# A change to a kernel

A Trainium2 kernel in raw Bass. Each change is traced through the code before it is run; then its result is given, and at the end why.

## The kernel

This version passes the check below.

~~~python
from contextlib import ExitStack
import concourse.bass as bass
from concourse import mybir
ALU = mybir.AluOpType
ACT = mybir.ActivationFunctionType
F32 = mybir.dt.float32
F32R = mybir.dt.float32r
AX_X = mybir.AxisListType.X
P = 128
EPS = 1e-5
PATCH, STRIDE = 16, 8
HEADS = 8
TOPK = 42
TAKEN = -2.0
def audio_tower(nc, x, tok_W, tok_b, w_qkv, w_out, b_out, w1, b1, w2, b2, router_w, router_b, out):
    B, T, D = x.shape
    E, _, H = w1.shape
    N = out.shape[1]
    M = N + 1
    HD = D // HEADS
    SCALE = float(HD) ** -0.5
    PAIRS = B // 2
    PN, PM = 2 * N, 2 * M
    TOK = B * N
    GP = 4
    GROUPS = PAIRS // GP
    GN = GP * PN
    TILES = TOK // P
    RT = -(-GN // P)
    rt_cols = [min(k * P, GN - P) for k in range(RT)]
    assert D == P and TOK % P == 0 and H == 2 * P and E * 2 == P and PATCH == 2 * STRIDE
    BLK = 512
    blocks = [(s, min(BLK, TOK - s)) for s in range(0, TOK, BLK)]
    NB = len(blocks)
    NG = NB // 2
    chunks = [(blocks[2 * c][0], blocks[2 * c][1] + blocks[2 * c + 1][1]) for c in range(NG)]
    HALVES = 2 * E
    DROP = E - TOPK
    ROUNDS = -(-DROP // 8)
    LASTDROP = DROP - 8 * (ROUNDS - 1)
    comb_dram = nc.dram_tensor("comb_scratch", (E, TOK), F32).ap()
    with ExitStack() as ctx:
        def sb(name, shape, dt=F32):
            return ctx.enter_context(nc.sbuf_tensor(name, shape, dt))
        def sem(name):
            return ctx.enter_context(nc.semaphore(name))
        ps = ctx.enter_context(nc.psum_tensor("ps", [P, 8, BLK], F32))
        ident = sb("ident", [P, P])
        ones_mean = sb("ones_mean", [P, P])
        ones_row = sb("ones_row", [1, P])
        centring = sb("centring", [P, P])
        eps_cols = sb("eps_cols", [P, GP])
        ones_sq = sb("ones_sq", [P, P])
        head_mask = sb("head_mask", [P, HEADS])
        parity_mask = sb("parity_mask", [PN, 2, HD])
        W_raw = sb("W_raw", [P, D * PATCH])
        bias_cols = sb("bias_cols", [P, 2])
        wqkv_sb = sb("wqkv_sb", [P, 3 * D])
        wout_sb = sb("wout_sb", [P, D])
        rw_sb = sb("rw_sb", [P, E])
        rb_sb = sb("rb_sb", [1, E])
        b1_raw = sb("b1_raw", [P, P])
        b1T = sb("b1T", [P, HALVES])
        b2_sb = sb("b2_sb", [E, D])
        b1_col = sb("b1_col", [P, 4, 1])
        zeros2 = sb("zeros2", [P, 4])
        pool_tick = sb("pool_tick", [P, 1])
        hT = sb("hT", [P, TOK])
        xn = sb("xn", [P, TOK])[:, :]
        combT_sb = sb("combT_sb", [E, TOK])
        inv = sb("inv", [P, 2, GP])
        minus_half = sb("minus_half", [P, GP])
        dve_tick = sb("dve_tick", [P, 1])
        q_st = sb("q_st", [P, 2, 2, 64])
        x_st = sb("x_st", [P, 2, 2, 2, N])
        gbuf = sb("gbuf", [P, 2, TOK])
        cbuf = sb("cbuf", [P, 2, TOK])
        SLOT = max(TOK, STRIDE * GP * PM)
        parts_hi = sb("parts_hi", [P, 2 * SLOT], F32R)
        parts_lo = sb("parts_lo", [P, 2 * SLOT], F32R)
        g_hi = parts_hi[:, 0:2 * TOK].rearrange("p (s n) -> p s n", s=2)
        g_lo = parts_lo[:, 0:2 * TOK].rearrange("p (s n) -> p s n", s=2)
        x_hi = sb("x_hi", [P, TOK], F32R)
        x_lo = sb("x_lo", [P, TOK], F32R)
        w_raw = sb("w_raw", [P, 2, 2 * H])
        w_hi = sb("w_hi", [P, 2, 2 * H], F32R)
        w_lo = sb("w_lo", [P, 2, 2 * H], F32R)
        gflat = gbuf[:, :, :].rearrange("p a b -> p (a b)")
        cflat = cbuf[:, :, :].rearrange("p a b -> p (a b)")
        xin = gflat[:, 0:GP * STRIDE * D].rearrange("p (a b) -> p a b", a=GP)
        XTN = STRIDE * GP * PM
        xT_hi = parts_hi[:, 0:2 * XTN].rearrange("p (s r a m) -> p s r a m", s=2, r=STRIDE, a=GP)
        xT_lo = parts_lo[:, 0:2 * XTN].rearrange("p (s r a m) -> p s r a m", s=2, r=STRIDE, a=GP)
        WT_hi = x_hi[:, 0:PATCH * P].rearrange("p (f e) -> p f e", f=PATCH)
        WT_lo = x_lo[:, 0:PATCH * P].rearrange("p (f e) -> p f e", f=PATCH)
        xc, sq, diag = (cflat[:, k * GN:(k + 1) * GN] for k in range(3))
        at = [0]
        def carve(cols):
            at[0] += cols
            return cflat[:, at[0] - cols:at[0]]
        k_blk = carve(4 * HEADS * N).rearrange("p (s b h n) -> p s b h n", s=2, b=2, h=HEADS)
        v_blk = carve(8 * D).rearrange("p (s b d) -> p s b d", s=4, b=2)
        prob = carve(4 * HEADS * N).rearrange("p (s h n) -> p s h n", s=4, h=HEADS)
        pT = carve(8 * P).rearrange("p (s c n) -> p s c n", s=2, c=4)
        assert at[0] <= 2 * TOK
        o_st = gflat[:, 0:2 * PN].rearrange("p (s n) -> p s n", s=2)
        smax = gflat[:, 320:320 + 2 * HEADS].rearrange("p (s h) -> p s h", s=2)
        ssum = gflat[:, 352:352 + 2 * HEADS].rearrange("p (s h) -> p s h", s=2)
        xc2, sq2, diag2 = (gflat[:, TOK + k * GN:TOK + (k + 1) * GN] for k in range(3))
        xg = gflat[:, TOK + 3 * GN:TOK + 4 * GN]
        GW = RT * E
        comb = W_raw[:, 0:GROUPS * GW]
        rflat = sb("rflat", [P, 3 * GW + 12 * RT])
        rp, rs, re = (rflat[:, k * GW:(k + 1) * GW].rearrange("p (t e) -> p t e", e=E) for k in range(3))
        rw = 3 * GW
        rtop = rflat[:, rw:rw + 8 * RT].rearrange("p (t k) -> p t k", k=8)
        rmax, rinv, rneg, rsum = (rflat[:, rw + (8 + k) * RT:rw + (9 + k) * RT] for k in range(4))
        combT = combT_sb[:, :]
        yT = gflat[:, 0:TOK]
        y_st = cflat[:, 0:TOK].rearrange("p (t d) -> p t d", d=D)
        s_const = sem("s_const")
        s_bias = sem("s_bias")
        s_small = sem("s_small")
        s_wraw = sem("s_wraw")
        s_wt = sem("s_wt")
        s_wt_hi = sem("s_wt_hi")
        s_wt_lo = sem("s_wt_lo")
        s_xzero = sem("s_xzero")
        s_xin = [sem(f"s_xin{p}") for p in range(GP)]
        s_xt = sem("s_xt")
        s_xt_hi = sem("s_xt_hi")
        s_xt_lo = sem("s_xt_lo")
        s_tok = sem("s_tok")
        s_tok_out = sem("s_tok_out")
        ln = {k: sem(f"s_ln_{k}") for k in ("xc", "sq", "var", "ve", "inv", "diag", "wide", "xn")}
        at_s = {k: sem(f"s_at_{k}") for k in ("xst", "qk", "q", "k", "vm", "s", "mx", "sub", "exp", "sum", "rec", "p", "t", "pt", "o",
                                              "ost", "pr", "res", "zero")}
        r_s = {k: sem(f"s_r_{k}") for k in ("xh", "xl", "lg", "dve", "sub", "act", "neg", "inv", "ex", "cw", "t", "ct", "b2")}
        s_dram = [sem(f"s_dram{c}") for c in range(3)]
        s_b1t = sem("s_b1t")
        s_b1 = sem("s_b1")
        w_loaded = [sem(f"w_loaded{s}") for s in range(2)]
        c_loaded = [sem(f"c_loaded{s}") for s in range(2)]
        c_first = [[sem(f"c_first{e}{c}") for c in range(3)] for e in range(2)]
        s_acc = sem("s_acc")
        w_split = sem("w_split")
        s_tick = sem("s_tick")
        s_centring = sem("s_centring")
        b1_ready = sem("b1_ready")
        w_hi_done = sem("w_hi_done")
        up_done = sem("up_done")
        gelu_done = sem("gelu_done")
        mul_done = sem("mul_done")
        hi_done = sem("hi_done")
        lo_done = sem("lo_done")
        down_done = sem("down_done")
        s_y = sem("s_y")
        s_yt = sem("s_yt")
        s_yst = sem("s_yst")
        s_out = sem("s_out")
        LAG = 5
        def runs(t, lag):
            return t is None or lag <= t < PAIRS + lag
        def turns(eng, attend, norm, route, finish=lambda i, q, t=None: None):
            for t in range(3 * GP):
                attend(t, t % 4, t)
                if t >= 2 * GP:
                    norm(0, GROUPS, t % 4)
                finish(t, t % 4, t)
            with eng.Fori(3, GROUPS) as j:
                for q in range(4):
                    attend(4 * j + q, q)
                    norm(j - 2, GROUPS + j - 2, q)
                    route(j - 3, q)
                    finish(4 * j + q, q)
            for t in range(PAIRS, PAIRS + 2 * GP):
                attend(t, t % 4, t)
                norm(t // 4 - 2, GROUPS + t // 4 - 2, t % 4)
                route(t // 4 - 3, t % 4)
                finish(t, t % 4, t)
        COMBINED = {PAIRS + 1: (0, 1), PAIRS + 2: (2, 3), PAIRS + 4: (4,), PAIRS + 5: (5,)}
        block = ctx.enter_context(nc.Block())
        OUT_TILES = [(t, min(t + 4, TILES)) for t in range(0, TILES, 4)]
        XT_STEPS = 2 * GP
        EX2 = E // 2 - 1
        @block.sync
        def _(sp):
            nc_ = sp
            nc_.dma_start(W_raw[:, :], tok_W).then_inc(s_wraw, 16)
            sp.wait_ge(s_xzero, 1)
            SPLIT = 32
            def frames(g, p):
                pair = g * GP + p
                rows = x[bass.ds(2 * pair, 2), 0:N * STRIDE, :].rearrange("b (m r) d -> m b (r d)", r=STRIDE)
                sp.dma_start(xin[0:2 * SPLIT, p, :], rows[0:SPLIT, :, :]).then_inc(s_xin[p], 16)
                sp.dma_start(xin[2 * SPLIT:PN, p, :], rows[SPLIT:N, :, :]).then_inc(s_xin[p], 16)
                rest = x[bass.ds(2 * pair, 2), N * STRIDE:T, :].rearrange("b r d -> b (r d)")
                sp.dma_start(xin[PN:PM, p, 0:(T - N * STRIDE) * D], rest).then_inc(s_xin[p], 16)
            for p in range(GP):
                frames(0, p)
            small = [(bias_cols[:, 0:1], tok_b.rearrange("(p a) -> p a", a=1)),
                     (bias_cols[:, 1:2], b_out.rearrange("(p a) -> p a", a=1)),
                     (wqkv_sb[:, :], w_qkv), (wout_sb[:, :], w_out), (rw_sb[:, :], router_w),
                     (rb_sb[:, :], router_b.rearrange("(a e) -> a e", a=1)),
                     (b1_raw[:, :], b1.rearrange("e (j h) -> (e j) h", j=2)), (b2_sb[:, :], b2)]
            for dst, src in small:
                sp.dma_start(dst, src).then_inc(s_small, 16)
            def weights(e, slot):
                sp.dma_start(w_raw[:, slot, 0:H], w1[bass.ds(e, 1), :, :].rearrange("a d h -> d (a h)")).then_inc(w_loaded[slot], 16)
                sp.dma_start(w_raw[:, slot, H:2 * H].rearrange("p (j d) -> p j d", j=2),
                             w2[bass.ds(e, 1), :, :].rearrange("a (j p) d -> p (a j) d", j=2)).then_inc(w_loaded[slot], 16)
            for e in range(2):
                weights(e, e)
            with sp.Fori(1, GROUPS) as g:
                for p in range(GP):
                    sp.wait_ge(s_xt, (g - 1) * XT_STEPS + 2 * p + 2)
                    frames(g, p)
            def combine(e, slot):
                sp.dma_start(cbuf[:, slot, :], comb_dram[bass.ds(e, 1), :].to_broadcast([P, TOK])).then_inc(c_loaded[slot], 16)
            for c, (s, n) in enumerate(chunks):
                sp.wait_ge(r_s["ct"], -(-(s + n) // GN))
                if c == 0:
                    sp.wait_ge(at_s["res"], PAIRS)
                sp.dma_start(comb_dram[:, s:s + n], combT[:, s:s + n]).then_inc(s_dram[c], 16)
                sp.wait_ge(s_dram[c], 16)
                for e in range(2):
                    sp.dma_start(cbuf[:, e, s:s + n], comb_dram[e:e + 1, s:s + n].to_broadcast([P, n])).then_inc(c_first[e][c], 16)
            with sp.Fori(0, EX2) as i:
                for slot in range(2):
                    sp.wait_ge(w_split, 2 * i + slot + 1)
                    weights(2 * i + 2 + slot, slot)
                    sp.wait_ge(mul_done, (2 * i + slot + 1) * 2 * NG)
                    combine(2 * i + 2 + slot, slot)
            rows = out.rearrange("b n d -> (b n) d").rearrange("(t p) d -> p t d", p=P)
            for c, (t0, t1) in enumerate(OUT_TILES):
                sp.wait_ge(s_yst, c + 1)
                sp.dma_start(rows[:, t0:t1, :], y_st[:, t0:t1, :]).then_inc(s_out, 16)
            sp.wait_ge(s_out, 16 * len(OUT_TILES))
        @block.gpsimd
        def _(pool):
            pool.memset(gflat[:, 0:GP * STRIDE * D], 0.0).then_inc(s_xzero, 1)
            pool.memset(pool_tick[:, :], 0.0).then_inc(s_tick, 1)
            pool.memset(ident[:, :], 0.0).then_inc(s_const, 1)
            pool.memset(ones_mean[:, :], 1.0 / D).then_inc(s_const, 1)
            pool.memset(ones_row[:, :], 1.0).then_inc(s_const, 1)
            pool.memset(eps_cols[:, :], EPS).then_inc(s_const, 1)
            pool.memset(minus_half[:, :], -0.5).then_inc(s_const, 1)
            pool.memset(ones_sq[:, :], 1.0).then_inc(s_const, 1)
            pool.memset(head_mask[:, :], 1.0).then_inc(s_const, 1)
            pool.memset(parity_mask[:, :, :], 1.0).then_inc(s_const, 1)
            pool.memset(zeros2[:, :], 0.0).then_inc(s_const, 1)
            pool.wait_ge(s_const, 9)
            pool.affine_select(out=ident[:, :], in_=ident[:, :], compare_op=ALU.not_equal, fill=1.0, base=0,
                               pattern=[[-1, P]], channel_multiplier=1).then_inc(s_const, 1)
            pool.affine_select(out=head_mask[:, :], in_=head_mask[:, :], compare_op=ALU.is_ge, fill=0.0, base=0,
                               pattern=[[-HD, HEADS]], channel_multiplier=1).then_inc(s_const, 1)
            pool.affine_select(out=parity_mask[:, 0, :], in_=parity_mask[:, 0, :], compare_op=ALU.is_ge, fill=0.0,
                               base=N - 1, pattern=[[0, HD]], channel_multiplier=-1).then_inc(s_const, 1)
            pool.affine_select(out=parity_mask[:, 1, :], in_=parity_mask[:, 1, :], compare_op=ALU.is_ge, fill=0.0,
                               base=-N, pattern=[[0, HD]], channel_multiplier=1).then_inc(s_const, 1)
            pool.wait_ge(s_const, 13)
            pool.affine_select(out=head_mask[:, :], in_=head_mask[:, :], compare_op=ALU.is_ge, fill=0.0, base=HD - 1,
                               pattern=[[HD, HEADS]], channel_multiplier=-1).then_inc(s_const, 1)
            pool.wait_ge(s_const, 14)
            def invert(n, a, dg):
                pool.wait_ge(ln["ve"], n + 1)
                pool.tensor_tensor(inv[0:PN, 1, :], inv[0:PN, 0, :], minus_half[0:PN, :], ALU.pow).then_inc(ln["inv"], 1)
                pool.wait_ge(ln["inv"], n + 1)
                pool.tensor_tensor(dg[0:PN, :].rearrange("p (a n) -> p a n", a=GP),
                                   ident[0:PN, 0:PN].rearrange("p (a n) -> p a n", a=1).to_broadcast([PN, GP, PN]),
                                   inv[0:PN, 1, :].rearrange("p (a n) -> p a n", n=1).to_broadcast([PN, GP, PN]),
                                   ALU.mult).then_inc(ln["diag"], 1)
            pool.memset(q_st[:, :, :, :], 0.0).then_inc(at_s["zero"], 1)
            def split(e, slot, use):
                first = isinstance(use, int)
                pool.wait_ge(w_loaded[slot], 32 * (use + 1))
                if not first:
                    pool.wait_ge(s_tick, e - 1)
                    pool.wait_ge(down_done, (e - 1) * 2 * NG)
                    pool.tensor_tensor(pool_tick[:, :], eps_cols[:, 0:1], eps_cols[:, 0:1], ALU.add).then_inc(s_tick, 1)
                pool.tensor_copy(w_hi[:, slot, :], w_raw[:, slot, :]).then_inc(w_hi_done, 1)
                pool.wait_ge(w_hi_done, e + 1)
                pool.tensor_tensor(w_lo[:, slot, :], w_raw[:, slot, :], w_hi[:, slot, :].bitcast(F32),
                                   ALU.subtract).then_inc(w_split, 1)
            for e in range(2):
                split(e, e, 0)
            with pool.Fori(0, GROUPS - 1) as g:
                invert(g, 0, diag)
            def stage(i, s):
                src = xn[:, bass.ds(i * PN, PN)].rearrange("p (n b) -> p b n", b=2)
                for c in range(2):
                    pool.tensor_copy(x_st[:, s, :, c, :], src).then_inc(at_s["xst"], 1)
            pool.wait_ge(ln["xn"], 1)
            for i in range(2):
                stage(i, i)
            invert(GROUPS - 1, 0, diag)
            pool.wait_ge(ln["xn"], GROUPS)
            def attend(i, q, t=None):
                if runs(t, 0) and (t is None or t >= 2):
                    pool.wait_ge(at_s["qk"], i - 1)
                    stage(i, q % 2)
                if runs(t, 3):
                    pool.wait_ge(at_s["rec"], i - 2)
                    s = (q - 3) % 4
                    pool.tensor_tensor(prob[:, s, :, :], prob[:, s, :, :],
                                       ssum[:, s % 2, :].rearrange("p (h a) -> p h a", a=1).to_broadcast([P, HEADS, N]),
                                       ALU.mult).then_inc(at_s["p"], 1)
            def norm(g, n, q):
                if q == 3:
                    invert(n, 1, diag2)
            def route(g, q):
                if q == 1:
                    pool.wait_ge(r_s["xh"], g + 1)
                    cols = bass.ds(g * GN, GN)
                    pool.tensor_tensor(x_lo[:, cols], xg, x_hi[:, cols].bitcast(F32), ALU.subtract).then_inc(r_s["xl"], 1)
            turns(pool, attend, norm, route)
            route(GROUPS - 1, 1)
            with pool.Fori(0, EX2) as i:
                for slot in range(2):
                    split(2 * i + 2 + slot, slot, i + 1)
        @block.tensor
        def _(pe):
            pe.wait_ge(s_const, 14)
            pe.wait_ge(s_wraw, 16)
            Wv = W_raw[:, :].rearrange("e (d f) -> e f d", f=PATCH)
            for f in range(PATCH):
                mm = pe.transpose(ps[:, 4 + f // 4, f % 4 * P:(f % 4 + 1) * P], Wv[:, f, :], ident[:, :])
                if f % 4 == 3:
                    mm.then_inc(s_wt, 1)
            def transpose_frames(g, k, first):
                p, half = k // 2, k % 2
                if half == 0:
                    pe.wait_ge(s_xin[p], 48 * (g + 1))
                if not (first and k < 4):
                    pe.wait_ge(s_xt_lo, g * XT_STEPS + k - 3)
                for c in range(4):
                    r = 4 * half + c
                    mm = pe.transpose(ps[:, k % 4, c * PM:(c + 1) * PM], xin[0:PM, p, r * D:(r + 1) * D],
                                      ident[0:PM, 0:PM])
                mm.then_inc(s_xt, 1)
            def embed(g, f, slot):
                r, s = f % STRIDE, f // STRIDE
                hi = xT_hi[:, slot, r, :, 2 * s:2 * s + PN]
                lo = xT_lo[:, slot, r, :, 2 * s:2 * s + PN]
                o = ps[:, 4 + slot, 0:GN]
                pe.matmul(o, WT_hi[:, f, :], lo, start=(f == 0), stop=False)
                pe.matmul(o, WT_lo[:, f, :], hi, start=False, stop=False)
                mm = pe.matmul(o, WT_hi[:, f, :], hi, start=False, stop=(f == PATCH - 1))
                if f == PATCH - 1:
                    mm.then_inc(s_tok, 1)
            def centre(g, n):
                if not (isinstance(n, int) and n == 0):
                    pe.wait_ge(ln["xn"], n)
                pe.matmul(ps[:, 7, 0:GN], centring[:, :], hT[:, bass.ds(g * GN, GN)],
                          start=True, stop=True).then_inc(ln["xc"], 1)
            def variance(n, squares):
                pe.wait_ge(ln["sq"], n + 1)
                for a in range(GP):
                    mm = pe.matmul(ps[0:PN, 7, GN + 2 * a:GN + 2 * a + 1], squares[:, a * PN:(a + 1) * PN], ones_mean[:, 0:1],
                                   start=True, stop=True)
                mm.then_inc(ln["var"], 1)
            def spread(n, dg):
                pe.wait_ge(ln["diag"], n + 1)
                pe.matmul(ps[:, 7, 0:GN], ones_sq[0:PN, :], dg[0:PN, :], start=True, stop=True).then_inc(ln["wide"], 1)
            def tokens(g, slot, last=False, first=False):
                pe.wait_ge(s_xt_lo, (g + 1) * XT_STEPS)
                for k in range(XT_STEPS):
                    if not last:
                        transpose_frames(g + 1, k, False)
                    for f in range(2 * k, 2 * k + 2):
                        embed(g, f, slot)
                    if k == 0 and not first:
                        pe.wait_ge(s_tok_out, g)
                        centre(g - 1, g - 1)
                    if k == 3 and not first:
                        variance(g - 1, sq)
                    if k == 6 and not first:
                        spread(g - 1, diag)
            for k in range(XT_STEPS):
                transpose_frames(0, k, True)
            pe.wait_ge(s_wt_lo, 4)
            pe.wait_ge(s_centring, 1)
            tokens(0, 0, first=True)
            tokens(1, 1)
            tokens(2, 0)
            with pe.Fori(1, GROUPS // 2 - 1) as j:
                tokens(2 * j + 1, 1)
                tokens(2 * j + 2, 0)
            tokens(GROUPS - 1, 1, last=True)
            pe.wait_ge(s_small, 16 * 8)
            def project_in(i, s, first):
                tok = xn[:, bass.ds(i * PN, PN)]
                if not first:
                    pe.wait_ge(at_s["k"], i - 1)
                pe.matmul(ps[:, s, 0:PN], wqkv_sb[:, 0:D], tok, start=True, stop=True)
                pe.matmul(ps[:, s, PN:2 * PN], wqkv_sb[:, D:2 * D], tok, start=True, stop=True)
                pe.wait_ge(at_s["xst"], 2 * i + 2)
                for b in range(2):
                    mm = pe.matmul(ps[0:PN, s, 2 * PN + b * D:2 * PN + (b + 1) * D], x_st[:, s, b, :, :],
                                   wqkv_sb[:, 2 * D:3 * D], start=True, stop=True)
                mm.then_inc(at_s["qk"], 1)
            pe.wait_ge(s_tok_out, GROUPS)
            centre(GROUPS - 1, GROUPS - 1)
            pe.transpose(ps[:, 6, 0:P], b1_raw[:, :], ident[:, :]).then_inc(s_b1t, 1)
            project_in(0, 0, True)
            variance(GROUPS - 1, sq)
            project_in(1, 1, True)
            spread(GROUPS - 1, diag)
            pe.wait_ge(ln["xn"], GROUPS)
            def scores(i, s, first):
                pe.wait_ge(at_s["k"], i + 1)
                if not first:
                    pe.wait_ge(at_s["sub"], i - 1)
                for b in range(2):
                    mm = pe.matmul(ps[64 * b:64 * b + 64, 2 + s, 0:HEADS * N], q_st[:, s, b, :], k_blk[:, s, b, :, :],
                                   start=True, stop=True)
                mm.then_inc(at_s["s"], 1)
            def flip(i, s4, first):
                pe.wait_ge(at_s["p"], i + 1)
                if not first:
                    pe.wait_ge(at_s["pt"], i)
                for c in range(4):
                    mm = pe.transpose(ps[0:PN, 4, c * P:(c + 1) * P], prob[:, s4, 2 * c:2 * c + 2, :], ident[:, :])
                mm.then_inc(at_s["t"], 1)
            def weigh(i, s, vs, first):
                pe.wait_ge(at_s["pt"], i + 1)
                if not first:
                    pe.wait_ge(at_s["ost"], i)
                for c in range(4):
                    for b in range(2):
                        rows = slice(32 * c, 32 * c + 32)
                        mm = pe.matmul(ps[rows, 5, b * N:(b + 1) * N], v_blk[0:PN, vs, b, rows],
                                       pT[0:PN, s, c, 64 * b:64 * b + N], start=True, stop=True)
                mm.then_inc(at_s["o"], 1)
            def project_out(i, s, first):
                pe.wait_ge(at_s["ost"], i + 1)
                if first:
                    pe.wait_ge(s_b1, 1)
                else:
                    pe.wait_ge(at_s["res"], i)
                pe.matmul(ps[:, 6, 0:PN], wout_sb[:, :], o_st[:, s, :], start=True, stop=True).then_inc(at_s["pr"], 1)
            def attend(i, q, t=None):
                if runs(t, 4):
                    weigh(i - 4, q % 2, q % 4, t == 4)
                if runs(t, 0) and (t is None or t >= 2):
                    project_in(i, q % 2, False)
                if runs(t, 1):
                    scores(i - 1, (q - 1) % 2, t in (1, 2))
                if runs(t, 3):
                    flip(i - 3, (q - 3) % 4, t == 3)
                if runs(t, 5):
                    project_out(i - 5, (q - 5) % 2, t == 5)
            def norm(g, n, q):
                if q == 1:
                    pe.wait_ge(at_s["res"], GP * (g + 1))
                    if not (isinstance(g, int) and g == 0):
                        pe.wait_ge(r_s["sub"], g)
                    centre(g, n)
                if q == 2:
                    variance(n, sq2)
                if q == 3:
                    spread(n, diag2)
            def route(g, q):
                if q == 0:
                    pe.wait_ge(ln["xn"], GROUPS + g + 1)
                    pe.matmul(ps[:, 7, 0:RT * E], ones_row[:, :], rb_sb[:, :].rearrange("p (a e) -> p a e", a=1)
                              .to_broadcast([1, RT, E]), start=True, stop=False, skip_group_check=True)
                    for k, at_col in enumerate(rt_cols):
                        mm = pe.matmul(ps[:, 7, k * E:(k + 1) * E], xg[:, at_col:at_col + P], rw_sb[:, :],
                                       start=False, stop=(k == RT - 1), skip_group_check=True)
                    mm.then_inc(r_s["lg"], 1)
            def combine(g, bank):
                pe.wait_ge(r_s["cw"], g + 1)
                for k, at_col in enumerate(rt_cols):
                    mm = pe.transpose(ps[0:E, bank, at_col:at_col + P], comb[:, (g * RT + k) * E:(g * RT + k + 1) * E],
                                      ident[:, :])
                mm.then_inc(r_s["t"], 1)
            def finish(i, q, t=None):
                if t == PAIRS + 1:
                    pe.wait_ge(at_s["k"], PAIRS)
                if t == PAIRS + 2:
                    pe.wait_ge(at_s["sub"], PAIRS)
                if t == PAIRS + 4:
                    pe.wait_ge(at_s["pt"], PAIRS)
                if t == PAIRS + 5:
                    pe.wait_ge(at_s["ost"], PAIRS)
                for g in COMBINED.get(t, ()):
                    combine(g, g)
            turns(pe, attend, norm, route, finish)
            route(GROUPS - 1, 0)
            def up(k0, t, w, free):
                s, n = blocks[t]
                slot, j = w
                if free:
                    pe.wait_ge(gelu_done, k0 + t - 1)
                cols = slice(j * P, (j + 1) * P)
                o = ps[:, 6 + t % 2, 0:n]
                pe.matmul(o, w_hi[:, slot, cols], x_lo[:, s:s + n], start=True, stop=False)
                pe.matmul(o, w_lo[:, slot, cols], x_hi[:, s:s + n], start=False, stop=False)
                pe.matmul(o, w_hi[:, slot, cols], x_hi[:, s:s + n], start=False, stop=True).then_inc(up_done, 1)
            def down(m0, t, w, gs, last=False):
                s, n = blocks[t]
                slot, j = w
                if t % 2 == 0:
                    pe.wait_ge(lo_done, m0 + t // 2 + 1)
                cols = slice(H + j * P, H + (j + 1) * P)
                o = ps[:, t, 0:n]
                pe.matmul(o, w_hi[:, slot, cols], g_lo[:, gs, s:s + n], start=False, stop=False, skip_group_check=True)
                pe.matmul(o, w_lo[:, slot, cols], g_hi[:, gs, s:s + n], start=False, stop=False, skip_group_check=True)
                mm = pe.matmul(o, w_hi[:, slot, cols], g_hi[:, gs, s:s + n], start=False, stop=last, skip_group_check=True)
                if last:
                    mm.then_inc(s_acc, 1)
                elif t % 2 == 1:
                    mm.then_inc(down_done, 1)
            def step(n, q):
                for t in range(NB):
                    if t == 0 and q % 2 == 0:
                        pe.wait_ge(w_split, (n + 2) // 2 if isinstance(n, int) else n[1])
                    nn = n if isinstance(n, int) else n[0]
                    up(nn * NB, t, (q // 2, q % 2), True)
                    pq = (q - 1) % 4
                    down((nn - 1) * NG, t, (pq // 2, pq % 2), pq % 2)
            pe.wait_ge(w_split, 1)
            pe.wait_ge(r_s["sub"], GROUPS)
            pe.wait_ge(r_s["xl"], GROUPS)
            for j in range(2):
                for t in range(NB):
                    up(j * NB, t, (0, j), j or t >= 2)
            for g in range(NB, GROUPS):
                pe.wait_ge(gelu_done, NB + g - 1)
                combine(g, g)
            pe.wait_ge(r_s["ct"], GROUPS)
            for t, (s, n) in enumerate(blocks):
                mm = pe.matmul(ps[:, t, 0:n], b2_sb[:, :], combT[:, s:s + n], start=True, stop=False, skip_group_check=True)
            mm.then_inc(r_s["b2"], 1)
            for t in range(NB):
                down(0, t, (0, 0), 0)
            for n in range(2, 5):
                step(n, n % 4)
            with pe.Fori(1, EX2) as i:
                for q in range(4):
                    step((4 * i + 1 + q, 2 * i + (q + 3) // 2), (1 + q) % 4)
            for n in range(4 * EX2 + 1, HALVES):
                step(n, n % 4)
            for t in range(NB):
                down((HALVES - 1) * NG, t, (1, 1), 1, last=True)
            for c, (t0, t1) in enumerate(OUT_TILES):
                pe.wait_ge(s_y, -(-t1 * P // GN))
                if c >= 2:
                    pe.wait_ge(s_yst, c - 1)
                for t in range(t0, t1):
                    mm = pe.transpose(ps[:, 6 + c % 2, (t - t0) * P:(t - t0 + 1) * P], yT[:, t * P:(t + 1) * P], ident[:, :])
                mm.then_inc(s_yt, 1)
        @block.scalar
        def _(act):
            for c in range(4):
                act.wait_ge(s_wt, c + 1)
                act.activation(WT_hi[:, 4 * c:4 * c + 4, :], ps[:, 4 + c, :].rearrange("p (f e) -> p f e", f=4),
                               ACT.Copy).then_inc(s_wt_hi, 1)
            def frames_hi(g, k, slot):
                act.wait_ge(s_xt, g * XT_STEPS + k + 1)
                p, half = k // 2, k % 2
                act.activation(xT_hi[:, slot, 4 * half:4 * half + 4, p, :],
                               ps[:, k % 4, 0:4 * PM].rearrange("p (r m) -> p r m", r=4), ACT.Copy).then_inc(s_xt_hi, 1)
            def tokens_out(g, slot):
                act.wait_ge(s_tok, g + 1)
                act.activation(hT[:, bass.ds(g * GN, GN)], ps[:, 4 + slot, 0:GN], ACT.Identity,
                               bias=bias_cols[:, 0:1]).then_inc(s_tok_out, 1)
            def square(n, c, squares):
                act.wait_ge(ln["xc"], n + 1)
                act.activation(c, ps[:, 7, 0:GN], ACT.Copy)
                act.activation(squares, ps[:, 7, 0:GN], ACT.Square).then_inc(ln["sq"], 1)
            def tokens(g, slot, last=False, first=False):
                if not first:
                    tokens_out(g - 1, 1 - slot)
                for k in range(XT_STEPS):
                    if not last:
                        frames_hi(g + 1, k, 1 - slot)
                    if k == 2 and not first:
                        square(g - 1, xc, sq)
            for k in range(XT_STEPS):
                frames_hi(0, k, 0)
            act.wait_ge(s_small, 16 * 8)
            tokens(0, 0, first=True)
            with act.Fori(0, GROUPS // 2 - 1) as j:
                tokens(2 * j + 1, 1)
                tokens(2 * j + 2, 0)
            tokens(GROUPS - 1, 1, last=True)
            tokens_out(GROUPS - 1, 1)
            square(GROUPS - 1, xc, sq)
            act.wait_ge(s_b1t, 1)
            act.activation(b1T[:, :], ps[:, 6, 0:P], ACT.Copy).then_inc(s_b1, 1)
            act.wait_ge(at_s["zero"], 1)
            def attend(i, q, t=None):
                if runs(t, 0):
                    act.wait_ge(at_s["qk"], i + 1)
                    s = q % 2
                    act.activation(q_st[:, s, :, 0:N], ps[:, s, 0:PN].rearrange("p (n b) -> p b n", b=2),
                                   ACT.Copy, scale=SCALE)
                    src = ps[0:PN, s, 2 * PN:2 * PN + 2 * D].rearrange("p (c u d) -> p c u d", u=2, d=HD)
                    dst = v_blk[0:PN, q, :, :].rearrange("p b (c u d) -> p (b c) u d", u=2, d=HD)
                    for u in range(2):
                        op = act.activation(dst[:, :, u, :], src[:, :, u, :], ACT.Copy, scale=parity_mask[0:PN, u, 0:1])
                    op.then_inc(at_s["q"], 1)
                if runs(t, 2):
                    act.wait_ge(at_s["sub"], i - 1)
                    s = (q - 2) % 4
                    act.activation(prob[:, s, :, :], prob[:, s, :, :], ACT.Exp).then_inc(at_s["exp"], 1)
            def combine(g, bank):
                act.wait_ge(r_s["t"], g + 1)
                act.activation(combT[:, g * GN:(g + 1) * GN], ps[0:E, bank, 0:GN], ACT.Copy).then_inc(r_s["ct"], 1)
            def finish(i, q, t=None):
                if runs(t, 4):
                    act.wait_ge(at_s["o"], i - 3)
                    act.activation(o_st[:, q % 2, :].rearrange("p (n b) -> p b n", b=2),
                                   ps[:, 5, 0:PN].rearrange("p (b n) -> p b n", b=2), ACT.Copy).then_inc(at_s["ost"], 1)
                if runs(t, 3):
                    act.wait_ge(at_s["t"], i - 2)
                    act.activation(pT[0:PN, (q - 3) % 2, :, :], ps[0:PN, 4, :].rearrange("p (c n) -> p c n", c=4),
                                   ACT.Copy).then_inc(at_s["pt"], 1)
                for g in COMBINED.get(t, ()):
                    combine(g, g)
            def norm(g, n, q):
                if q == 2:
                    square(n, xc2, sq2)
            def route(g, q):
                if q == 1:
                    act.wait_ge(r_s["sub"], g + 1)
                    act.activation(rp, rp, ACT.Exp).then_inc(r_s["act"], 1)
                    act.wait_ge(r_s["act"], g + 1)
                    act.activation(rs[:, :, ::-1], rp, ACT.Copy, scale=-1.0).then_inc(r_s["neg"], 1)
                    act.activation(x_hi[:, bass.ds(g * GN, GN)], xg, ACT.Copy).then_inc(r_s["xh"], 1)
                if q == 2:
                    act.wait_ge(r_s["inv"], g + 1)
                    for k in range(RT):
                        op = act.activation(re[:, k, :], rp[:, k, :], ACT.Exp, scale=rinv[:, k:k + 1], bias=rneg[:, k:k + 1])
                    op.then_inc(r_s["ex"], 1)
            turns(act, attend, norm, route, finish)
            for q in range(3):
                route(GROUPS - 1, q)
            def gelu(n, t, gs, b):
                s, m = blocks[t]
                act.wait_ge(up_done, n * NB + t + 1)
                act.activation(gbuf[:, gs, s:s + m], ps[:, 6 + t % 2, 0:m], ACT.Gelu,
                               bias=b1_col[:, b, :]).then_inc(gelu_done, 1)
            def high(m, c, gs, free):
                s, n = chunks[c]
                act.wait_ge(mul_done, m + 1)
                if free:
                    act.wait_ge(down_done, m + 1 - 2 * NG)
                act.activation(g_hi[:, gs, s:s + n], gbuf[:, gs, s:s + n], ACT.Copy).then_inc(hi_done, 1)
            def step(n, gs, first, early, q=None):
                b = n if q is None else q
                if b % 2 == 0:
                    act.wait_ge(b1_ready, n // 2 + 1 if q is None else 2 * i + q // 2 + 1)
                for c in range(NG):
                    if not early:
                        act.wait_ge(lo_done, (n - 2) * NG + c + 1)
                    gelu(n, 2 * c, gs, b)
                    gelu(n, 2 * c + 1, gs, b)
                    if c == 0:
                        if not first:
                            high(n * NG - 1, NG - 1, 1 - gs, b >= 3 or q is not None)
                    else:
                        high(n * NG + c - 1, c - 1, gs, not early)
            act.wait_ge(b1_ready, 1)
            for n in range(2):
                for t in range(NB):
                    gelu(n, t, n, n)
            for g in range(NB, GROUPS):
                combine(g, g)
            for c in range(NG):
                high(c, c, 0, False)
            for c in range(NG - 1):
                high(NG + c, c, 1, False)
            step(2, 0, False, False)
            step(3, 1, False, False)
            with act.Fori(1, HALVES // 4) as i:
                for q in range(4):
                    step(4 * i + q, q % 2, False, False, q)
            high(HALVES * NG - 1, NG - 1, 1, True)
            for c, (t0, t1) in enumerate(OUT_TILES):
                act.wait_ge(s_yt, c + 1)
                act.activation(y_st[:, t0:t1, :], ps[:, 6 + c % 2, 0:(t1 - t0) * P].rearrange("p (t d) -> p t d", d=D),
                               ACT.Copy).then_inc(s_yst, 1)
        @block.vector
        def _(dve):
            for c in range(4):
                dve.wait_ge(s_wt_hi, c + 1)
                dve.tensor_tensor(WT_lo[:, 4 * c:4 * c + 4, :], ps[:, 4 + c, :].rearrange("p (f e) -> p f e", f=4),
                                  WT_hi[:, 4 * c:4 * c + 4, :].bitcast(F32), ALU.subtract).then_inc(s_wt_lo, 1)
            def frames_lo(g, k, slot):
                dve.wait_ge(s_xt_hi, g * XT_STEPS + k + 1)
                p, half = k // 2, k % 2
                rows = slice(4 * half, 4 * half + 4)
                dve.tensor_tensor(xT_lo[:, slot, rows, p, :], ps[:, k % 4, 0:4 * PM].rearrange("p (r m) -> p r m", r=4),
                                  xT_hi[:, slot, rows, p, :].bitcast(F32), ALU.subtract).then_inc(s_xt_lo, 1)
            def plus_eps(n):
                dve.wait_ge(ln["var"], n + 1)
                dve.tensor_tensor(inv[0:PN, 0, :], ps[0:PN, 7, GN:GN + 2 * GP].rearrange("p (a b) -> p a b", b=2)[:, :, 0],
                                  eps_cols[0:PN, :], ALU.add).then_inc(ln["ve"], 1)
            def normal(dst, n, c):
                dve.wait_ge(ln["wide"], n + 1)
                dve.tensor_tensor(dst, c, ps[:, 7, 0:GN], ALU.mult).then_inc(ln["xn"], 1)
            def tokens(g, slot, last=False, first=False):
                for k in range(XT_STEPS):
                    if not last:
                        frames_lo(g + 1, k, 1 - slot)
                    if k == 4 and not first:
                        plus_eps(g - 1)
                    if k == 7 and not first:
                        normal(xn[:, bass.ds((g - 1) * GN, GN)], g - 1, xc)
            for k in range(XT_STEPS):
                frames_lo(0, k, 0)
            dve.wait_ge(s_const, 14)
            dve.tensor_tensor(centring[:, :], ident[:, :], ones_mean[:, :], ALU.subtract).then_inc(s_centring, 1)
            tokens(0, 0, first=True)
            with dve.Fori(0, GROUPS // 2 - 1) as j:
                tokens(2 * j + 1, 1)
                tokens(2 * j + 2, 0)
            tokens(GROUPS - 1, 1, last=True)
            plus_eps(GROUPS - 1)
            normal(xn[:, (GROUPS - 1) * GN:GROUPS * GN], GROUPS - 1, xc)
            dve.wait_ge(s_const, 14)
            dve.wait_ge(ln["xn"], GROUPS)
            def hidden_biases(e, slot):
                dve.tensor_tensor(b1_col[:, 2 * slot:2 * slot + 2, 0], b1T[:, bass.ds(2 * e, 2)], zeros2[:, 0:2],
                                  ALU.add).then_inc(b1_ready, 1)
            dve.wait_ge(s_b1, 1)
            hidden_biases(0, 0)
            def wide_heads(v):
                return v.rearrange("p (h a) -> p h a", a=1).to_broadcast([P, HEADS, N])
            def mask(i, s):
                dve.wait_ge(at_s["q"], i + 1)
                for b in range(2):
                    src = ps[:, s, PN:2 * PN].rearrange("p (n b) -> p b n", b=2)[:, b:b + 1, :]
                    op = dve.tensor_tensor(k_blk[:, s, b, :, :], src.to_broadcast([P, HEADS, N]),
                                           wide_heads(head_mask[:, :]), ALU.mult)
                op.then_inc(at_s["k"], 1)
            def shift(i, s, s4):
                sc = ps[:, 2 + s, 0:HEADS * N].rearrange("p (h n) -> p h n", h=HEADS)
                dve.wait_ge(at_s["s"], i + 1)
                dve.reduce_max(smax[:, s, :], sc, AX_X).then_inc(at_s["mx"], 1)
                dve.wait_ge(at_s["mx"], i + 1)
                dve.tensor_tensor(prob[:, s4, :, :], sc, wide_heads(smax[:, s, :]), ALU.subtract).then_inc(at_s["sub"], 1)
            def total(i, s, first):
                if not first:
                    dve.wait_ge(at_s["p"], i - 1)
                dve.wait_ge(at_s["exp"], i + 1)
                dve.reduce_sum(ssum[:, s % 2, :], prob[:, s, :, :], AX_X).then_inc(at_s["sum"], 1)
                dve.wait_ge(at_s["sum"], i + 1)
                dve.reciprocal(ssum[:, s % 2, :], ssum[:, s % 2, :]).then_inc(at_s["rec"], 1)
            def residual(i):
                dve.wait_ge(at_s["pr"], i + 1)
                own = hT[:, bass.ds(i * PN, PN)]
                dve.scalar_tensor_tensor(out=own, in0=ps[:, 6, 0:PN], scalar=bias_cols[:, 1:2], in1=own,
                                         op0=ALU.add, op1=ALU.add).then_inc(at_s["res"], 1)
            def attend(i, q, t=None):
                if runs(t, 0):
                    mask(i, q % 2)
                if runs(t, 1):
                    shift(i - 1, (q - 1) % 2, (q - 1) % 4)
                if runs(t, 2):
                    total(i - 2, (q - 2) % 4, t in (2, 3))
                if runs(t, 5):
                    residual(i - 5)
            def norm(g, n, q):
                if q == 2:
                    plus_eps(n)
                if q == 3:
                    if not (isinstance(g, int) and g == 0):
                        dve.wait_ge(r_s["xl"], g)
                    normal(xg, n, xc2)
            CHAIN = 2 * ROUNDS + 7
            def wide(v):
                return v.rearrange("p (t a) -> p t a", a=1).to_broadcast([P, RT, E])
            def chain(g, k, op, tick=False):
                op.then_inc(r_s["dve"], 1)
                dve.wait_ge(r_s["dve"], g * CHAIN + k)
                if tick:
                    dve.memset(dve_tick[:, :], 0.0)
            def search(g, rnd, k):
                for t in range(RT):
                    op = dve.max(rtop[:, t, :], rs[:, t, :])
                chain(g, k, op, rnd < ROUNDS - 1)
                if rnd == ROUNDS - 1:
                    k += 1
                    chain(g, k, dve.memset(rtop[:, :, LASTDROP:8], TAKEN), True)
                for t in range(RT):
                    op = dve.match_replace(rs[:, t, :], rtop[:, t, :], rs[:, t, :], TAKEN)
                chain(g, k + 1, op, rnd < ROUNDS - 1)
            def route(g, q):
                if q == 0:
                    scores = ps[:, 7, 0:RT * E].rearrange("p (t e) -> p t e", e=E)
                    dve.wait_ge(r_s["lg"], g + 1)
                    chain(g, 1, dve.reduce_max(rmax, scores, AX_X))
                    dve.tensor_tensor(rp, scores, wide(rmax), ALU.subtract).then_inc(r_s["sub"], 1)
                if q == 1:
                    dve.wait_ge(r_s["act"], g + 1)
                    chain(g, 2, dve.reduce_sum(rsum, rp, AX_X))
                    chain(g, 3, dve.reciprocal(rinv, rsum))
                    dve.wait_ge(r_s["neg"], g + 1)
                    dve.tensor_scalar(rneg, rinv, -1.0, None, ALU.mult).then_inc(r_s["inv"], 1)
                    search(g, 0, 4)
                if q == 2:
                    search(g, 1, 6)
                if q == 3:
                    search(g, 2, 8)
                    dve.wait_ge(r_s["ex"], g + 1)
                    chain(g, 11, dve.scalar_tensor_tensor(out=re, in0=rs[:, :, ::-1], scalar=TAKEN / 2 - 0.5, in1=re,
                                                          op0=ALU.is_gt, op1=ALU.mult))
                    chain(g, 12, dve.reduce_sum(rsum, re, AX_X))
                    chain(g, 13, dve.reciprocal(rsum, rsum))
                    dve.tensor_tensor(comb[:, bass.ds(g * GW, GW)].rearrange("p (t e) -> p t e", e=E), re, wide(rsum),
                                      ALU.mult).then_inc(r_s["cw"], 1)
            assert ROUNDS == 3
            turns(dve, attend, norm, route)
            for q in range(4):
                route(GROUPS - 1, q)
            def mul(m, c, gs, cs, loaded, first):
                s, n = chunks[c]
                if first:
                    dve.wait_ge(c_first[cs][c], 16)
                elif loaded is not None:
                    dve.wait_ge(c_loaded[cs], loaded)
                dve.wait_ge(gelu_done, 2 * m + 2)
                dve.tensor_tensor(gbuf[:, gs, s:s + n], gbuf[:, gs, s:s + n], cbuf[:, cs, s:s + n],
                                  ALU.mult).then_inc(mul_done, 1)
            def low(m, c, gs):
                s, n = chunks[c]
                dve.wait_ge(hi_done, m + 1)
                dve.tensor_tensor(g_lo[:, gs, s:s + n], gbuf[:, gs, s:s + n], g_hi[:, gs, s:s + n].bitcast(F32),
                                  ALU.subtract).then_inc(lo_done, 1)
            def step(n, q, loaded, first, e=None):
                for c in range(NG):
                    if c == 1 and q % 2 == 0 and e is not None:
                        hidden_biases(e + 1, 1 - q // 2)
                    mul(n * NG + c, c, q % 2, q // 2, loaded if c == 0 and q % 2 == 0 else None, loaded is None and q % 2 == 0)
                    if c:
                        low(n * NG + c - 1, c - 1, q % 2)
                    elif not first:
                        low(n * NG - 1, NG - 1, 1 - q % 2)
            for n in range(4):
                step(n, n, None, n == 0, n // 2)
            with dve.Fori(1, HALVES // 4 - 1) as i:
                for q in range(4):
                    step(4 * i + q, q, 16 * i, False, 2 * i + q // 2)
            for q in range(4):
                n = HALVES - 4 + q
                step(n, q, 16 * (n // 4), False, n // 2 if q < 2 else None)
            low(HALVES * NG - 1, NG - 1, 1)
            total = ps[:, 0:NB, :].rearrange("p b n -> p (b n)")
            for g in range(GROUPS):
                cols = slice(g * GN, (g + 1) * GN)
                dve.wait_ge(s_acc, (g + 1) * GN // BLK + 1 if g < GROUPS - 1 else NB)
                dve.tensor_tensor(yT[:, cols].rearrange("p (a b n) -> p a b n", a=GP, b=2),
                                  total[:, cols].rearrange("p (a n b) -> p a b n", a=GP, b=2),
                                  hT[:, cols].rearrange("p (a n b) -> p a b n", a=GP, b=2), ALU.add).then_inc(s_y, 1)
_INS = ["x", "L0_tok_W", "L0_tok_b", "L0_attn_w_qkv", "L0_attn_w_out", "L0_attn_b_out", "L0_ffn_w1", "L0_ffn_b1",
        "L0_ffn_w2", "L0_ffn_b2", "L0_ffn_router_w", "L0_ffn_router_b"]
def kernel(**inputs):
    import numpy as np
    import concourse.bacc as bacc
    from concourse.bass_utils import run_bass_kernel_spmd
    nc = bacc.Bacc("TRN2", target_bir_lowering=False, num_devices=1)
    arrays, args = {}, []
    for name in _INS:
        a = np.ascontiguousarray(inputs[name])
        arrays[f"in_{name}"] = a
        args.append(nc.dram_tensor(f"in_{name}", a.shape, mybir.dt.from_np(a.dtype), kind="ExternalInput").ap())
    clips, frames, width = arrays["in_x"].shape
    patches = -(-(frames - PATCH) // STRIDE) + 1
    y = nc.dram_tensor("out_y", (clips, patches, width), F32, kind="ExternalOutput").ap()
    audio_tower(nc, *args, y)
    r = run_bass_kernel_spmd(nc, [arrays], core_ids=[0])
    return r.results[0]["out_y"]
~~~

## The check

Each version is built for the chip and then run in the instruction-level simulator with its race detector on. The run must end, and the outputs must be finite and agree with the reference within bounds. A version can fail by a data race, a semaphore race, a deadlock, NaN or inf, wrong values, a read of memory that it has not written, or a refusal by the build. The simulator fills memory that was never written with NaN and refuses most reads of bytes that still belong to an earlier tile.

## Change 1, to the kernel above

~~~diff
--- before.py
+++ after.py
@@ -179,6 +179,7 @@
                 route(t // 4 - 3, t % 4)
                 finish(t, t % 4, t)
         COMBINED = {PAIRS + 1: (0, 1), PAIRS + 2: (2, 3), PAIRS + 4: (4,), PAIRS + 5: (5,)}
+        LAST_COMBINED = (0, 3)
         block = ctx.enter_context(nc.Block())
         OUT_TILES = [(t, min(t + 4, TILES)) for t in range(0, TILES, 4)]
         XT_STEPS = 2 * GP
@@ -664,11 +665,12 @@
                     else:
                         high(n * NG + c - 1, c - 1, gs, not early)
             act.wait_ge(b1_ready, 1)
+            combine(GROUPS - 2, 0)
             for n in range(2):
                 for t in range(NB):
                     gelu(n, t, n, n)
-            for g in range(NB, GROUPS):
-                combine(g, g)
+                    if (n, t) == LAST_COMBINED:
+                        combine(GROUPS - 1, 1)
             for c in range(NG):
                 high(c, c, 0, False)
             for c in range(NG - 1):
~~~

### Trace

1. The diff, hunk by hunk.
 - Hunk 1 adds the Python tuple `LAST_COMBINED = (0, 3)`. It touches no memory.
 - Hunk 2, scalar queue only: `combine(GROUPS - 2, 0)` is added after `act.wait_ge(b1_ready, 1)` and before the first gelu. It waits on r_s["t"], reads PSUM bank 0, writes `combT` and increments r_s["ct"].
 - In the same hunk, `combine(GROUPS - 1, 1)` is added after the gelu of (n, t) = (0, 3), reading bank 1.
 - The old loop `for g in range(NB, GROUPS): combine(g, g)`, which followed the twelve gelus, is removed. The tensor queue is not touched.

2. Sizes. The shapes of x and out are not printed, but the code fixes the counts. `combine(g, g)` on the tensor queue uses bank g, so GROUPS ≤ 8. COMBINED places combine(5) at turn PAIRS + 5, before the routes of the last two groups have finished. There it waits for `r_s["cw"]` ≥ 6, which needs GROUPS - 2 ≥ 6. Hence GROUPS = 8 and PAIRS = 32. Accumulators occupy banks 0 to NB-1 and `up` uses banks 6 and 7; with groups 0 to 5 in COMBINED and the rest in `range(NB, GROUPS)`, NB = 6 and NG = 3.

3. How many increments of r_s["t"] exist before the expert phase? The only one is `mm.then_inc(r_s["t"], 1)` in the tensor queue's combine. COMBINED calls it at t = 33 (groups 0, 1), 34 (2, 3), 36 (4) and 37 (5). The first static loop ends at t = 11. The Fori passes t = None, which gets the empty tuple. The last loop runs t = 32..39 and meets all four keys. So r_s["t"] = 6 after the turns.

4. Scalar queue after the turns. The six matching combines leave r_s["ct"] = 6, then come route(7, 0..2). `b1_ready` ≥ 1 is met early by `hidden_biases(0, 0)`, so this wait closes. Next comes combine(6, 0), with `act.wait_ge(r_s["t"], g + 1)`, a wait for 7. The value is 6, so a seventh tensor-side combine is required.

5. Tensor queue after route(7, 0). It waits for w_split 1, r_s["sub"] 8 and r_s["xl"] 8. The scalar side's route(7, 1) writes `x_hi` ahead of the new combine, and route(7, 2) also precedes it, so these waits are met. Then `up(j * NB, t, (0, j), j or t >= 2)` runs:
 - t = 0 and t = 1: no gelu wait, up_done = 2.
 - t = 2: `pe.wait_ge(gelu_done, k0 + t - 1)` is a wait for 1.
 - A middle case, j = 0 and t = 5, would wait for 4; the last, j = 1 and t = 5, for 10.
 - Only afterwards does g = 6 reach `pe.wait_ge(gelu_done, NB + g - 1)`, a wait for 11, before its combine into bank 6. For g = 7 the wait is 12.

6. Can gelu_done reach 1? Its only increment is the scalar queue's `ACT.Gelu` activation, and the first one now stands behind the wait for r_s["t"] = 7. The Trainium skill's page "PSUM — Partial Sum Buffer" says the scalar engine's queue is strict FIFO, so the gelu cannot pass the combine. Tensor holds at gelu_done ≥ 1 and scalar at r_s["t"] ≥ 7: a cycle.

7. Could another queue break it? Vector reaches `dve.wait_ge(gelu_done, 2 * m + 2)` and stops. Sync needs r_s["ct"] ≥ ceil((s + n) / GN) and increments neither semaphore. Pool's later splits wait for down_done. None increments r_s["t"] or gelu_done.

8. Second added combine, (7, 1). It waits for r_s["t"] = 8 after four gelus, but the tensor combine for group 7 waits for gelu_done = 12. That is another cycle of the same kind, never reached.

9. Banks. The new scalar reads name banks 0 and 1, while the unchanged tensor loop writes groups 6 and 7 to banks 6 and 7. The scalar side would copy stale data into `combT`. This too lies behind the unmet waits. `LAST_COMBINED` is defined before its use, and the operand is a legal fp32 PSUM read, so nothing points to a build refusal on operands.

10. Weighing. The stale banks would give wrong values, but the scalar queue never executes those reads. The cycle between r_s["t"] and gelu_done involves no timing and holds on every schedule, before any output tile is stored. The forecast is a deadlock on entering the expert phase.

Verdict before the run: it deadlocks (chance of passing: 2 in 100).

### Result

The version deadlocked.

~~~text
DeadlockException: Deadlock detected!
simulate(): machine quiescent with 54 timeline(s) still parked — deadlock:
  core 0 I-1851: parked on SemWait { wait: SyncWait { sync_type: semaphore, id: 179, ant_name: Some("gelu_done"), wait_mode: sem_ge_imm, wait_value: Some(1), wait_reg: None }, receive_overhead_ns: 29 }
  core 0 I-1873: parked on Device
~~~

## Trying a fix

Steps 5 and 6 found it: the parked wait on `gelu_done` (id 179), value 1, matches the tensor queue's `up` at t = 2. The repair can issue both tensor combines at the scalar queue's new positions, in step 9's banks 0 and 1, once earlier reads there finish.

~~~diff
--- before.py
+++ after.py
@@ -525,10 +525,11 @@
             pe.wait_ge(r_s["sub"], GROUPS)
             pe.wait_ge(r_s["xl"], GROUPS)
+            pe.wait_ge(r_s["ct"], GROUPS - 2)
+            combine(GROUPS - 2, 0)
             for j in range(2):
                 for t in range(NB):
                     up(j * NB, t, (0, j), j or t >= 2)
-            for g in range(NB, GROUPS):
-                pe.wait_ge(gelu_done, NB + g - 1)
-                combine(g, g)
+                    if (j, t) == LAST_COMBINED:
+                        combine(GROUPS - 1, 1)
             pe.wait_ge(r_s["ct"], GROUPS)
             for t, (s, n) in enumerate(blocks):
~~~

Tensor now raises r_s["t"] to 7 before any gelu wait and to 8 after the fourth `up`, before it needs `gelu_done` 5. The wait for r_s["ct"] 6 covers the scalar reads of banks 0 and 1, and the kept wait for 8 guards the bias matmuls. The risk is an unordered reuse of a bank or of `combT`. Banks 6 and 7 stay guarded by the gelu waits in `up`, so a pass is likely. Chance of passing: 92 in 100.

The patched version passed the check.

The run confirms that the repaired order passes the check; the patched version was not run on a chip. The patch cures the fault and keeps the change's two early scalar combines. The waits that it puts ahead of the first `up`, r_s["cw"] ≥ 7 and r_s["ct"] ≥ 6, are already met when the kept waits for r_s["sub"] 8 and r_s["xl"] 8 close: the vector queue raises r_s["cw"] to 7 before r_s["sub"] to 8, and r_s["xl"] 8 needs r_s["xh"] 8, which the scalar queue raises after its sixth r_s["ct"]. The first `up` into each of banks 6 and 7 has no gelu wait; the kept wait for r_s["sub"] 8 orders it after the vector queue's last earlier reads of those banks. The group 6 combine could also stand after `up` (0, 1), ahead of the first gelu wait. No run tested the added r_s["ct"] wait alone.

## Why change 1 failed

The deciding rule, from the code and the skill's strict-FIFO statement, is that a queue cannot pass an unmet wait to reach the increment that its partner needs. The starting kernel escaped because its scalar queue issued all twelve gelus before its late combines, so the tensor queue's gelu waits could be met. The same waits would hang a chip (not run).

The trace in hindsight. The forecast of the trace was right, and steps 4 to 6 decided it. Recounted, the waits 4, 10, 11 and 12 in steps 5 and 8 hold, as does the derivation of 8 groups. The bank mismatch of step 9 is real in the code, but its reads were never reached, so its effect was not run; the patched version does not have it, since both queues now name banks 0 and 1. The second cycle of step 8 is gone there too. The sizes in step 2 are inferred from the code, since the shapes are unprinted.

To carry over. When a consumer's handshake is moved earlier on one engine's queue, find the producer's matching increment and check that no wait ahead of it depends on work now queued behind the moved handshake, and that both sides still name the same PSUM bank.
